# A change to a kernel

A Trainium2 kernel in Tile. Each change is traced through the code before it is run; then its result is given, and at the end why.

## The kernel

This version passes the check below. Parts that the changes do not touch are left out, as marked.

~~~python
from contextlib import ExitStack
import concourse.bass as bass
import concourse.bass_isa as bass_isa
import concourse.tile as tile
from concourse import mybir
from concourse.masks import make_identity
from concourse._compat import with_exitstack
F32 = mybir.dt.float32
AF = mybir.ActivationFunctionType
ALU = mybir.AluOpType
AX = mybir.AxisListType
PSUM = bass.MemoryType.PSUM
P = 128
# ... lines 14 to 38 left out
    out: bass.AP,
):
    nc = tc.nc
    B, T, D = x.shape
    NK, C = ctx_768.shape[1:]
    INNER = w_q.shape[1]
    H, HD = 16, 64
    FF = w1.shape[1]
    C2 = C - P
# ... lines 48 to 59 stand in the diff
    of = out.rearrange("b t d -> (b t) d")
# ... lines 61 to 68 stand in the diff
    xr = xf.rearrange("(i p) d -> p i d", p=P)
    rw_T = {n: const.tile([P, 2, D], F32, name=f"{n}_T") for n in ("Wk", "Wv", "Wr", "Wo")}
    bias_rows = const.tile([P, 3, D], F32, name="bias_rows")
    cols = const.tile([P, 5, 2], F32, name="cols")
# ... lines 73 to 79 stand in the diff
    def stats_of(pool, tiles, name):
        n = len(tiles)
        mv = pool.tile([P, n, 2], F32, tag="mv", name=f"mv_{name}")
        rstd = pool.tile([P, n], F32, tag="rstd", name=f"rstd_{name}")
        for k, i in enumerate(tiles):
            st = pool.tile([P, 6], F32, tag="st", name=f"st_{name}_{k}", bufs=4)
            nc.vector.bn_stats(st, x_sb[:, i, :])
            nc.vector.bn_aggr(mv[:, k, :], st)
        rstd_of(rstd, mv[:, :, 1])
        return mv, rstd
    rp = ctx.enter_context(tc.tile_pool(name="rw", bufs=1))
    with ExitStack() as st_b:
        with ExitStack() as st_a:
            kp = st_a.enter_context(tc.tile_pool(name="keys", bufs=2))
            cpool = st_a.enter_context(tc.tile_pool(name="ctx", bufs=1))
            ap = st_a.enter_context(tc.tile_pool(name="attn", bufs=1))
            dp = st_a.enter_context(
                tc.tile_pool(name="folded", bufs=1, space=bass.MemoryType.DRAM)
# ... lines 98 to 110 stand in the diff
                    n = (NB1, NBL)[k]
                    keys = slice(k * NB1 * BL, (k * NB1 + n) * BL)
                    for e in range(2):
                        a = 2 * k + e
                        for s in range(NS):
                            c0 = s * C2 + e * BL
                            nc.sync.dma_start(
                                c[a * BL : (a + 1) * BL, s, 0:n, :],
                                ctx_768[b, keys, c0 : c0 + BL].rearrange("(m q) r -> q m r", q=BL),
                            )
                return c
            def q_load(b):
                q = kp.tile([P, NS, H * T], F32, tag="q", name=f"q_{b}")
                for r0 in (0, C2):
                    nc.sync.dma_start(
                        q[r0 : r0 + C2, :, :],
                        q_dram[b // QB][b % QB].rearrange("(s p) n -> p s n", p=C2),
                    )
                return q
            TG = QB * T
# ... lines 131 to 141 stand in the diff
            def turned_x(tg, xn, sp, sps):
                xnT = sp.tile([P, 2, TG], F32, tag="xnT", name=f"xnT_{tg}", bufs=2)
                for c in range(2):
# ... lines 145 to 157 stand in the diff
                            xn = normed_x(tg + 1, sp)
# ... lines 159 to 165 stand in the diff
                        qTs.append(qT)
                        for k in range(2):
                            hp = 2 * g + k
                            pq = sps.tile([P, TG], F32, tag="ps", name=f"q_ps_{tg}_{hp}")
                            for c in range(2):
                                nc.tensor.matmul(
                                    pq,
                                    lhsT=wq_sb[:, c, hp * P : (hp + 1) * P],
                                    rhs=xnT[:, c, :],
# ... lines 175 to 177 left out
                            nc.scalar.activation(qT[:, k, :], pq, AF.Copy, scale=HD**-0.5)
                    if e == 1 and more:
                        following = turned_x(tg + 1, xn, sp, sps)
                    for g, qT in zip((2 * e, 2 * e + 1), qTs):
                        lo = sp.tile([P, QB, 4, T], F32, tag="q_lo", name=f"q_lo_{tg}_{g}", bufs=2)
                        for k in range(2):
                            pl = [
                                sps.tile([P, QB, T], F32, tag="f", name=f"ql_ps_{tg}_{g}_{k}_{o}", bufs=6)
                                for o in range(2)
                            ]
                            for o in range(2):
                                nc.tensor.matmul(
                                    pl[o],
                                    lhsT=wkT[o * HD : (o + 1) * HD, 2 * g + k, 0:P],
                                    rhs=qT[o * HD : (o + 1) * HD, k, :],
                                    start=True,
                                    stop=True,
                                )
                            nc.vector.tensor_copy(lo[:, :, 2 * k, :], pl[0])
                            nc.scalar.copy(lo[:, :, 2 * k + 1, :], pl[1])
                        ns = slice(4 * g * T, (4 * g + 4) * T)
                        nc.sync.dma_start(
# ... lines 200 to 205 stand in the diff
                            for o in range(2)
                        ]
                        for n in range(2):
                            for o in range(2):
                                nc.tensor.matmul(
                                    ph[o][n * C2 : (n + 1) * C2, :, :],
                                    lhsT=wkT[o * HD : (o + 1) * HD, 4 * e + 2 * n + k, P:C],
                                    rhs=qTs[n][o * HD : (o + 1) * HD, k, :],
                                    start=True,
                                    stop=True,
                                )
                        nc.vector.tensor_copy(hi[:, :, 2 * k, :], ph[0])
                        if e == 1 and not more:
                            nc.scalar.copy(hi[:, :, 2 * k + 1, :], ph[1])
                        else:
                            nc.vector.tensor_copy(hi[:, :, 2 * k + 1, :], ph[1])
                    for n in range(2):
                        ns = slice((8 * e + 4 * n) * T, (8 * e + 4 * n + 4) * T)
                        store = nc.sync.dma_start(
# ... lines 225 to 255 stand in the diff
                halves = [slice(n * INNER // 2, (n + 1) * INNER // 2) for n in range(2)]
                for n, ns in enumerate(halves):
                    nc.sync.dma_start(wk_lo[:, ns], w_kv[0:P, ns])
                    nc.sync.dma_start(wk_hi[:, ns], w_kv[P:C, ns])
                    if n == 0:
                        nc.sync.dma_start(x_sb[:, 0:2, :], xr[:, 0:2, :])
                        nc.sync.dma_start(x_sb[:, 2:4, :], xr[:, 2:4, :])
                for ns in halves:
# ... lines 264 to 269 stand in the diff
                    for k in range(2):
                        hp = 2 * g + k
                        nc.tensor.transpose(ps[:, k, 0:P], wk_lo[:, hp * P : (hp + 1) * P], ident)
                        nc.tensor.transpose(
                            ps[:, k, P:C], wk_hi[:, hp * P : (hp + 1) * P], ident[0:C2, 0:C2]
                        )
# ... lines 276 to 282 stand in the diff
            nats = {}
            aw = st_a.enter_context(tc.tile_pool(name="late", bufs=1))
            wv_lo = aw.tile([P, INNER], F32, name="wv_lo")
            wv_hi = aw.tile([P, INNER], F32, name="wv_hi")
            wo_sb = aw.tile([P, INNER // P, D], F32, name="wo_sb")
            def late_loads():
                nc.sync.dma_start(wv_lo, w_kv[0:P, INNER : 2 * INNER])
                for r0 in (0, C2):
                    nc.sync.dma_start(wv_hi[r0 : r0 + C2, :], w_kv[P:C, INNER : 2 * INNER])
                nc.sync.dma_start(wo_sb, w_out.rearrange("(c p) n -> p c n", p=P))
                tags = iter(("xn", "in_k", "in_v", "in_r", "e", "ev", "num", "den"))
                for n, w in (("Wk", Wk), ("Wv", Wv), ("Wr", Wr), ("Wo", Wo)):
                    nats[n] = [
                        rp.tile([P, D], F32, tag=next(tags), name=f"nat_{n}_{c}") for c in range(2)
# ... lines 297 to 310 left out
            ps_s = st_a.enter_context(tc.tile_pool(name="ps_s", bufs=2, space=PSUM))
            ps_o = st_a.enter_context(tc.tile_pool(name="ps_o", bufs=1, space=PSUM))
            def matmul(out, lhsT, rhs, start, stop):
                for o in range(2):
                    rs = slice(o * P // 2, (o + 1) * P // 2)
                    last = nc.tensor.matmul(
                        out[rs], lhsT=lhsT[:, rs], rhs=rhs, start=start, stop=stop,
                        skip_group_check=True,
                    )
                return last
            def bank(shape, name):
                return ps_m.tile(shape, F32, tag="m", name=name)
            def turn(n):
                ps = bank([P, 2, D], f"rw_ps_{n}")
                for hc in range(2):
                    for oc in range(2):
                        nc.tensor.transpose(
                            ps[:, hc, oc * P : (oc + 1) * P],
# ... lines 329 to 345 stand in the diff
                def norm(self):
                    i = self.i
                    mv, rstd = stats_of(rp, [i], f"ln2_{i}")
                    self.xn = rp.tile([P, D], F32, tag="xn", name=f"xn_ln2_{i}")
                    nc.vector.tensor_scalar(
                        self.xn, x_sb[:, i, :], mv[:, 0, 0:1], rstd[:, 0:1], ALU.subtract, ALU.mult
                    )
                def mix(self):
                    i = self.i
                    pt = bank([P, 2, 2, T], f"xT_ln2_{i}")
                    for c in range(2):
                        nc.tensor.transpose(pt[:, c, :, :], self.xn[:, c * P : (c + 1) * P], ident)
# ... lines 358 to 373 left out
                def proj(self, n, w):
                    ps = bank([P, 2, 2, T], f"{w}_ps_{self.i}")
# ... lines 376 to 385 left out
                def project(self):
                    i = self.i
                    shape = [P, 2, 2, T]
                    pk = self.proj(0, "Wk")
                    pv = self.proj(1, "Wv")
                    self.ek = rp.tile(shape, F32, tag="in_k", name=f"ek_{i}")
# ... lines 392 to 397 left out
                    self.ekv = rp.tile(shape, F32, tag="in_v", name=f"ekv_{i}")
                    self.ev = rp.tile(shape, F32, tag="ev", name=f"ev_{i}")
                    nc.vector.tensor_tensor(self.ekv, self.ek, pv, ALU.mult)
                    nc.vector.tensor_tensor(self.ev, self.e, pv, ALU.mult)
                def gate(self):
                    i = self.i
                    pr = self.proj(2, "Wr")
                    self.er = rp.tile([P, 2, 2, T], F32, tag="in_r", name=f"er_{i}")
                    nc.scalar.activation(self.er, pr, AF.Exp, scale=-1.0)
                def scan(self):
                    i = self.i
                    num = rp.tile([P, 2, 2, T], F32, tag="num", name=f"num_{i}")
                    den = rp.tile([P, 2, 2, T], F32, tag="den", name=f"den_{i}")
                    for acc, src in ((num, self.ekv), (den, self.ek)):
# ... lines 412 to 418 stand in the diff
                        nc.vector.tensor_tensor(
                            to[:, :, :, 1:T], to[:, :, :, 1:T], acc[:, :, :, 0 : T - 1], ALU.add
                        )
                    nc.vector.scalar_tensor_tensor(
                        self.e, self.er, 1.0, self.e, ALU.add, ALU.mult
                    )
                    nc.vector.reciprocal(self.e, self.e)
                    self.rw = rp.tile([P, 2, P], F32, tag="xn", name=f"rwv_{i}")
                    nc.vector.tensor_tensor(
                        self.rw, self.ev.rearrange("p c b t -> p c (b t)"),
                        self.e.rearrange("p c b t -> p c (b t)"), ALU.mult,
                    )
                def out(self):
                    i = self.i
                    py = bank([P, D], f"ry_{i}")
                    for c in range(2):
                        matmul(
                            py,
                            lhsT=self.rw[:, c, :],
                            rhs=rw_T["Wo"][:, c, :],
                            start=(c == 0),
                            stop=(c == 1),
                        )
                    nc.vector.tensor_tensor(x_sb[:, i, :], x_sb[:, i, :], py, ALU.add)
# ... lines 443 to 453 stand in the diff
                        for k in range(2):
                            rs = slice(k * C2, (k + 1) * C2)
                            nc.tensor.matmul(
                                ps[:, k, :],
                                lhsT=cT[rs, s, i * P : (i + 1) * P],
                                rhs=q[rs, s, js : js + HALF],
                                start=(s == 0),
                                stop=(s == NS - 1),
                            )
# ... lines 463 to 526 stand in the diff
                    nc.vector.transpose(turned, self.den.rearrange("p (k q) -> p k q", q=BL))
                    few = aw.tile([P, HALF // BL], F32, tag="few", name=f"few_{u}")
                    nc.vector.reciprocal(few, turned[:, :, 0])
                    self.rden = aw.tile([P, HALF // BL, BL], F32, tag="den", name=f"rden_{u}")
# ... lines 531 to 583 stand in the diff
                def vproj(self):
                    i = self.i
                    self.outT = aw.tile([P, NP, P], F32, tag="outT", name=f"outT_{i}")
                    for j in range(2):
                        pv = bank([P, NG, P], f"v_ps_{i}_{j}")
                        for g in range(NG):
                            for n, w in ((0, wv_lo), (1, wv_hi)):
                                for k in range(2):
                                    h = j * NP + 2 * g + k
                                    nc.tensor.matmul(
                                        pv[k * HD : (k + 1) * HD, g, :],
                                        lhsT=w[:, h * HD : (h + 1) * HD],
                                        rhs=self.oT[:, n, h, :],
                                        start=(n == 0),
                                        stop=(n == 1),
                                    )
                        nc.scalar.copy(self.outT[:, j * NG : (j + 1) * NG, :], pv)
                def yproj(self):
                    i = self.i
                    py = bank([P, D], f"y_ps_{i}")
                    for k in range(NP):
                        matmul(
                            py,
                            lhsT=self.outT[:, k, :],
                            rhs=wo_sb[:, k, :],
                            start=(k == 0),
                            stop=(k == NP - 1),
                        )
                    nc.vector.tensor_tensor(x_sb[:, i, :], x_sb[:, i, :], py, ALU.add)
                    nc.vector.tensor_tensor(
                        x_sb[:, i, :], x_sb[:, i, :], bias_rows[:, 0, :], ALU.add
# ... lines 615 to 629 stand in the diff
                    fill = {2: [out.yproj], 6: [older.out] if i else []}
                elif phase == 2 and i >= 0:
                    fill = {6: [mixer.mix]}
# ... lines 633 to 645 stand in the diff
                        q_tiles[b + 1] = q_load(b + 1)
                mb = max_all(u, mx)
                if u == 1:
                    with tc.issue_after(top.ins):
# ... lines 650 to 658 stand in the diff
                if j == 0 and 0 < b < B - 1:
                    cT_next = ctx_prep(b + 1)
                elif j == 1:
                    cT = cT_next
                if phase == 0 and i > 0:
                    older.scan()
                if phase == 0 and i >= 0:
# ... lines 666 to 672 stand in the diff
                    c_tiles[b] = ctx_load(b)
# ... lines 674 to 684 stand in the diff
            last.av_hi()
            last.out()
            older.scan()
            out.vproj()
            out.yproj()
        NB = 4
        TB = NT * P // NB
        TT = TB // P
        NF = FF // P
        wp = st_b.enter_context(tc.tile_pool(name="fw", bufs=1))
        fp = st_b.enter_context(tc.tile_pool(name="ff", bufs=2))
        pp_t = st_b.enter_context(tc.tile_pool(name="pp_t", bufs=1, space=PSUM))
        pp_m = st_b.enter_context(tc.tile_pool(name="pp_m", bufs=3, space=PSUM))
# ... lines 698 to 702 left out
        def normed(nb):
            tiles = [nb * TT + k for k in range(TT)]
            mv, rstd = stats_of(fp, tiles, f"ln3_{nb}")
            xn = fp.tile([P, TT, D], F32, tag="xn", name=f"xn_ln3_{nb}")
# ... lines 707 to 712 left out
            for c in range(2):
                pt = pp_t.tile([P, TB], F32, tag="t", name=f"xT_ln3_{nb}_{c}")
# ... lines 715 to 720 left out
        def ffn(nb, xT, between):
            hT = fp.tile([P, NF, TB], F32, tag="hT", name=f"hT_{nb}", bufs=1)
            for f in range(NF):
                ps = pp_m.tile([P, TB], F32, tag="mm", name=f"h_ps_{nb}_{f}")
# ... lines 725 to 787 left out
def kernel(**inputs):
# ... lines 789 to 795 left out
    for name in _INS:
        a = _np.ascontiguousarray(inputs[name])
        arrays[f"in_{name}_dram"] = a
        args.append(nc.dram_tensor(f"in_{name}_dram", a.shape, _mybir.dt.from_np(a.dtype), kind="ExternalInput").ap())
    for i, (shape, dtype) in enumerate(_OUTS):
        dt = _mybir.dt.from_np(_np.dtype(dtype))
        args.append(nc.dram_tensor(f"out_{i}_dram", shape, dt, kind="ExternalOutput").ap())
# ... lines 803 to 807 left out
~~~

## The check

Each version is built for the chip and then run in the instruction-level simulator with its race detector on. The run must end, and the outputs must be finite and agree with the reference within bounds. A version can fail by a data race, a semaphore race, a deadlock, NaN or inf, wrong values, a read of memory that it has not written, or a refusal by the build. The simulator fills memory that was never written with NaN and refuses most reads of bytes that still belong to an earlier tile. Tile gives a tile its slot at its first write; tiles of one tag take their slots in the order in which the code first writes them, while other ready work may be reordered; a deadlock over slots is found when the kernel is built.

## Change 1, to the kernel above

~~~diff
--- before.py
+++ after.py
@@ -48,12 +48,12 @@
     NT = B * T // P
     NP = H // 2
     KC = NK // P
-    KR = NK - KC * P
-    NCK = KC + 1
+    KR = NK - 1 - KC * P
+    HH = H // 4 * T
     NS = C // C2
     BL = 32
     NB1 = KC * P // 2 // BL
-    NBL = (NK - KC * P // 2) // BL
+    NBL = (NK - 1 - KC * P // 2) // BL
     KT = NBL * BL
     HALF = H // 2 * T
     xf = x.rearrange("b t d -> (b t) d")
@@ -61,8 +61,6 @@
     const = ctx.enter_context(tc.tile_pool(name="const", bufs=1))
     ident = const.tile([P, P], F32, name="ident")
     make_identity(nc, ident)
-    ones = const.tile([P, T], F32, name="ones")
-    nc.gpsimd.memset(ones, 1.0)
     root = const.tile([P, 4], F32, name="root")
     nc.gpsimd.memset(root, -0.5)
     x_sb = const.tile([P, NT, D], F32, name="x_sb")
@@ -73,7 +71,11 @@
     b1_sb = const.tile([P, FF // P], F32, name="b1_sb")
     omm = const.tile([P, 3, 2], F32, name="omm")
     td = const.tile([P, 2], F32, name="td")
-    td_rows = const.tile([P, 2, T], F32, name="td_rows")
+    cod = const.tile([P, 2, B], F32, name="cod")
+    nc.gpsimd.memset(cod[C2:P, 1, :], 0.0)
+    rows = [const.tile([P, 2 * P], F32, name=f"rows_{k}") for k in range(2)]
+    for r in rows:
+        nc.gpsimd.memset(r[:, C : 2 * P], 0.0)
     def rstd_of(dst, var):
         nc.vector.tensor_scalar(dst, var, EPS, None, ALU.add)
         nc.gpsimd.tensor_tensor(dst, dst, root[:, 0 : dst.shape[1]], ALU.pow)
@@ -98,13 +100,25 @@
             )
             QB = 8
             q_dram = [dp.tile([QB, C, H * T], F32, name=f"q_dram_{g}") for g in range(B // QB)]
+            o_dram = [dp.tile([H, QB, QB * T], F32, name=f"o_dram_{g}") for g in range(B // QB)]
+            def odd_load(u):
+                b, j = divmod(u, 2)
+                k = b % QB
+                odd = ap.tile([P, H // 2, T], F32, tag="odd", name=f"odd_{u}", bufs=2)
+                src = o_dram[b // QB][j * H // 2 : (j + 1) * H // 2, k, k * T : (k + 1) * T]
+                nc.sync.dma_start(odd, src.partition_broadcast(P))
+                return odd.rearrange("p h t -> p (h t)")
             def ctx_load(b):
-                c = cpool.tile([P, NCK, C], F32, tag="c", name=f"c_{b}")
+                c = cpool.tile([P, KC, C], F32, tag="c", name=f"c_{b}")
                 nc.sync.dma_start(
                     c[:, 0:KC, :], ctx_768[b, 0 : KC * P, :].rearrange("(c p) d -> p c d", p=P)
                 )
-                nc.sync.dma_start(c[0:KR, KC, :], ctx_768[b, KC * P : NK, :])
                 return c
+            def rows_load(b):
+                for r0 in (0, C2):
+                    nc.sync.dma_start(
+                        rows[b % 2][r0 : r0 + KR, 0:C], ctx_768[b, KC * P : NK - 1, :]
+                    )
             def blocks_load(b):
                 c = cpool.tile([P, NS, NBL, BL], F32, tag="cb", name=f"cb_{b}")
                 for k in range(2):
@@ -131,11 +145,14 @@
             NX = TG // P
             def normed_x(tg, sp):
                 mv, rstd = stats_of(sp, [tg * NX + k for k in range(NX)], f"ln1_{tg}")
-                xn = sp.tile([P, NX, D], F32, tag="xn", name=f"xn_{tg}")
+                xn = [
+                    rp.tile([P, D], F32, tag=tag, name=f"xn_{tg}_{tag}")
+                    for tag in ("in_k", "in_v", "in_r", "ev")
+                ]
                 for k in range(NX):
                     i = tg * NX + k
                     nc.vector.tensor_scalar(
-                        xn[:, k, :], x_sb[:, i, :], mv[:, k, 0:1], rstd[:, k : k + 1],
+                        xn[k], x_sb[:, i, :], mv[:, k, 0:1], rstd[:, k : k + 1],
                         ALU.subtract, ALU.mult,
                     )
                 return xn
@@ -145,13 +162,54 @@
                     pt = sps.tile([P, TG], F32, tag="ps", name=f"xnT_ps_{tg}_{c}")
                     for k in range(NX):
                         nc.tensor.transpose(
-                            pt[:, k * P : (k + 1) * P], xn[:, k, c * P : (c + 1) * P], ident
+                            pt[:, k * P : (k + 1) * P], xn[k][:, c * P : (c + 1) * P], ident
                         )
                     copied = nc.vector.tensor_copy(xnT[:, c, :], pt)
                 return xnT, copied
-            def queries(tg, xnT, copied, sp, sps, wq_sb, wkT, room):
+            def last_keys(codn, wk_lo, wk_hi, kodT, sps):
+                pc = sps.tile([P, 2, B], F32, tag="ps", name="cod_ps")
+                nc.tensor.transpose(pc[:, 0, :], codn[:, 0:P], ident[0:B, 0:B])
+                nc.tensor.transpose(pc[0:C2, 1, :], codn[:, P:C], ident[0:B, 0:B])
+                nc.vector.tensor_copy(cod[:, 0, :], pc[:, 0, :])
+                nc.vector.tensor_copy(cod[0:C2, 1, :], pc[0:C2, 1, :])
+                pk = sps.tile([P, NP, B], F32, tag="ps", name="kod_ps")
+                for n, w, rs in ((0, wk_lo, slice(0, P)), (1, wk_hi, slice(0, C2))):
+                    for hp in range(NP):
+                        nc.tensor.matmul(
+                            pk[:, hp, :],
+                            lhsT=w[:, hp * P : (hp + 1) * P],
+                            rhs=cod[rs, n, :],
+                            start=(n == 0),
+                            stop=(n == 1),
+                            skip_group_check=True,
+                        )
+                nc.vector.tensor_copy(kodT, pk)
+            def odd_scores(tg, e, kodT, qTs, od, sps):
+                po = [
+                    sps.tile([P, TG], F32, tag="f", name=f"odd_ps_{tg}_{e}_{o}", bufs=6)
+                    for o in range(2)
+                ]
+                for k in range(4):
+                    for o in range(2):
+                        nc.tensor.matmul(
+                            po[o][k * B : (k + 1) * B, :],
+                            lhsT=kodT[o * HD : (o + 1) * HD, 4 * e + k, :],
+                            rhs=qTs[k // 2][o * HD : (o + 1) * HD, k % 2, :],
+                            start=True,
+                            stop=True,
+                        )
+                nc.vector.tensor_copy(od[:, 0, :], po[0])
+                nc.scalar.copy(od[:, 1, :], po[1])
+                for k in range(4):
+                    r0 = k * B + tg * QB
+                    h0 = 8 * e + 2 * k
+                    nc.sync.dma_start(
+                        o_dram[tg][h0 : h0 + 2].rearrange("o b n -> b o n"), od[r0 : r0 + QB]
+                    )
+            def queries(tg, xnT, copied, sp, sps, wq_sb, wkT, room, kodT, codn, wk_lo, wk_hi, spare):
                 more = tg + 1 < B // QB
                 following = None, None
+                all_q = []
                 for e in range(NP // 4):
                     if e == 0 and more:
                         with tc.issue_after(copied.ins):
@@ -159,7 +217,7 @@
                     hi = sp.tile([P, QB, 4, T], F32, tag="q_hi", name=f"q_hi_{tg}_{e}", bufs=2)
                     qTs = []
                     for g in (2 * e, 2 * e + 1):
-                        slot = (tg * NP // 2 + g) % 6
+                        slot = (tg * NP // 2 + g) % 5
                         qT = room[1][:, slot * 2 * TG : (slot + 1) * 2 * TG].rearrange(
                             "p (k t) -> p k t", k=2
                         )
@@ -200,6 +258,7 @@
                             q_dram[tg][:, 0:P, ns].rearrange("b p n -> p b n"),
                             lo.rearrange("p b h t -> p b (h t)"),
                         )
+                    all_q.append(qTs)
                     for k in range(2):
                         ph = [
                             sps.tile([P, QB, T], F32, tag="f", name=f"qh_ps_{tg}_{e}_{k}_{o}", bufs=6)
@@ -225,31 +284,38 @@
                             q_dram[tg][:, P:C, ns].rearrange("b p n -> p b n"),
                             hi[n * C2 : (n + 1) * C2].rearrange("p b h t -> p b (h t)"),
                         )
+                    if e == 1 and tg == 0:
+                        last_keys(codn, wk_lo, wk_hi, kodT, sps)
+                    if e == 1:
+                        for n in range(2):
+                            odd_scores(tg, n, kodT, all_q[n], spare[n], sps)
                 return following, store
             def ctx_prep(b):
                 c = b_tiles[b]
-                cT = kp.tile([P, NS, KT + 1], F32, tag="cT", name=f"cT_{b}")
-                with nc.allow_non_contiguous_dma(reason="one key"):
-                    nc.sync.dma_start(
-                        cT[C2:P, :, KT : KT + 1],
-                        ctx_768[b, NK - 1 : NK, :].rearrange("n (s p) -> p s n", p=C2),
-                    )
+                cT = kp.tile([P, NS, KT], F32, tag="cT", name=f"cT_{b}")
                 for s in range(NS):
                     nc.vector.transpose(cT[:, s, 0 : NB1 * BL], c[:, s, 0:NB1, :])
                 nc.vector.transpose(cT[C2:P, :, NB1 * BL : KT], c[C2:P, :, NB1:NBL, :])
-                nc.sync.dma_start(cT[0:C2, :, NB1 * BL : KT + 1], cT[C2:P, :, NB1 * BL : KT + 1])
+                nc.sync.dma_start(cT[0:C2, :, NB1 * BL : KT], cT[C2:P, :, NB1 * BL : KT])
                 return cT
             with tc.tile_pool(name="setup", bufs=1) as sp, tc.tile_pool(
                 name="setup_ps", bufs=2, space=PSUM
             ) as sps:
                 room = [
-                    ap.tile([P, NCK * HALF], F32, tag="s_sb", name=f"room_{k}", bufs=2)
+                    ap.tile([P, KC * HALF], F32, tag="s_sb", name=f"room_{k}", bufs=2)
                     for k in range(2)
                 ]
-                sizes = [INNER, INNER, 2 * INNER, NP * C]
-                at = [sum(sizes[:k]) for k in range(5)]
-                wk_lo, wk_hi, wq_sb, wkT = [room[0][:, at[k] : at[k + 1]] for k in range(4)]
-                wk_hi = wk_hi[0:C2]
+                sizes = [INNER, INNER, 2 * INNER, NP * C, NP * B, C]
+                at = [sum(sizes[:k]) for k in range(7)]
+                wk_lo, wk_hi, wq_sb, wkT, kodT, codn = [
+                    room[0][:, at[k] : at[k + 1]] for k in range(6)
+                ]
+                wk_hi, codn = wk_hi[0:C2], codn[0:B]
+                kodT = kodT.rearrange("p (h b) -> p h b", b=B)
+                spare = [
+                    ap.tile([P, 2, TG], F32, tag="m2", name="spare"),
+                    room[1][:, 5 * 2 * TG :].rearrange("p (o t) -> p o t", o=2),
+                ]
                 wq_sb = wq_sb.rearrange("p (c n) -> p c n", c=2)
                 wkT = wkT.rearrange("p (h c) -> p h c", c=C)
                 wqr = w_q.rearrange("(c p) n -> p c n", p=P)
@@ -264,6 +330,7 @@
                     nc.sync.dma_start(wq_sb[:, :, ns], wqr[:, :, ns])
                 for n in range(4, NT, 4):
                     nc.sync.dma_start(x_sb[:, n : n + 4, :], xr[:, n : n + 4, :])
+                nc.sync.dma_start(codn, ctx_768[:, NK - 1, :])
                 b_tiles = {0: blocks_load(0)}
                 for g in range(NP // 2):
                     ps = sps.tile([P, 2, C], F32, tag="ps", name=f"wkT_ps_{g}")
@@ -276,7 +343,7 @@
                     nc.scalar.copy(wkT[:, 2 * g : 2 * g + 2, :], ps)
                 turned = turned_x(0, normed_x(0, sp), sp, sps)
                 for tg in range(B // QB):
-                    turned, store = queries(tg, *turned, sp, sps, wq_sb, wkT, room)
+                    turned, store = queries(tg, *turned, sp, sps, wq_sb, wkT, room, kodT, codn, wk_lo, wk_hi, spare)
                     if tg == 1:
                         q_tiles = {0: q_load(0)}
                         cT = ctx_prep(0)
@@ -329,17 +396,13 @@
                             nats[n][oc][:, hc * P : (hc + 1) * P],
                             ident,
                         )
-                nc.scalar.copy(rw_T[n], ps)
+                return nc.scalar.copy(rw_T[n], ps)
             def decay(ins):
                 with tc.issue_after(ins.ins):
                     nc.vector.tensor_scalar(omm, cols[:, 2:5, :], -1.0, 1.0, ALU.mult, ALU.add)
                     nc.vector.tensor_scalar(td, cols[:, 0, :], 1.0, None, ALU.mult)
                     nc.scalar.activation(td, td, AF.Exp)
                     nc.scalar.activation(td, td, AF.Exp, scale=-1.0)
-                    for c in range(2):
-                        nc.vector.tensor_scalar(
-                            td_rows[:, c, :], ones, td[:, c : c + 1], None, ALU.mult
-                        )
             class Mixing:
                 def __init__(self, i):
                     self.i = i
@@ -412,7 +475,7 @@
                         for c in range(2):
                             for b in range(2):
                                 nc.vector.tensor_tensor_scan(
-                                    acc[:, c, b, :], td_rows[:, c, :], src[:, c, b, :],
+                                    acc[:, c, b, :], td[:, c : c + 1].to_broadcast([P, T]), src[:, c, b, :],
                                     0.0, ALU.mult, ALU.add,
                                 )
                     for to, acc in ((self.ev, num), (self.e, den)):
@@ -443,11 +506,32 @@
                     nc.vector.tensor_tensor(
                         x_sb[:, i, :], x_sb[:, i, :], bias_rows[:, 1, :], ALU.add
                     )
-            def scores(u, cT, q, hooks):
+            def rest_scores(b, cT, q):
+                rest = ap.tile([P, 2, HH], F32, tag="rest", name=f"rest_{b}", bufs=2)
+                ps = ps_s.tile([P, 2, HALF], F32, tag="s", name=f"rest_ps_{b}")
+                for s in range(NS):
+                    for k in range(2):
+                        rs = slice(k * C2, (k + 1) * C2)
+                        for o in range(2):
+                            n0 = k * HALF + o * HH
+                            nc.tensor.matmul(
+                                ps[o * KR : (o + 1) * KR, k, 0:HH],
+                                lhsT=cT[rs, s, NB1 * BL : KT],
+                                rhs=q[rs, s, n0 : n0 + HH],
+                                start=(s == 0),
+                                stop=(s == NS - 1),
+                                skip_group_check=True,
+                            )
+                nc.scalar.copy(rest, ps[:, :, 0:HH])
+                return rest
+            def with_rest(op, whole, rest):
+                for o in range(2):
+                    rs, ns = slice(o * KR, (o + 1) * KR), slice(o * HH, (o + 1) * HH)
+                    nc.vector.tensor_tensor(whole[rs, ns], whole[rs, ns], rest[rs], op)
+            def scores(u, cT, q, rest, odd, hooks):
                 js = u % 2 * HALF
-                s_sb = ap.tile([P, NCK, HALF], F32, tag="s_sb", name=f"s_sb_{u}", bufs=2)
+                s_sb = ap.tile([P, KC, HALF], F32, tag="s_sb", name=f"s_sb_{u}", bufs=2)
                 m2 = ap.tile([P, 2, HALF], F32, tag="m2", name=f"m2_{u}")
-                mx = ap.tile([P, HALF], F32, tag="mx", name=f"mx_{u}")
                 for i in range(KC // 2):
                     ps = ps_s.tile([P, 2, HALF], F32, tag="s", name=f"s_ps_{u}_{i}")
                     for s in range(NS):
@@ -463,64 +547,57 @@
                     copied = nc.scalar.copy(s_sb[:, 2 * i : 2 * i + 2, :], ps)
                     if i == 1:
                         nc.vector.tensor_tensor(m2, s_sb[:, 0:2, :], s_sb[:, 2:4, :], ALU.max)
+                        with_rest(ALU.max, m2[:, 0, :], rest)
                     elif i > 1:
                         nc.vector.tensor_tensor(m2, m2, s_sb[:, 2 * i : 2 * i + 2, :], ALU.max)
+                    if i == 4:
+                        nc.vector.tensor_tensor(m2[:, 1, :], m2[:, 1, :], odd, ALU.max)
                     with tc.issue_after(copied.ins):
                         for hook in hooks.get(i, ()):
                             hook()
-                HH = HALF // 2
-                ps = ps_s.tile([P, 2, HALF], F32, tag="s", name=f"s_ps_{u}_r")
-                for s in range(NS):
-                    for k in range(2):
-                        rs = slice(k * C2, (k + 1) * C2)
-                        nc.tensor.matmul(
-                            ps[0:KR, k, 0:HH],
-                            lhsT=cT[rs, s, NB1 * BL : KT + 1],
-                            rhs=q[rs, s, js + k * HH : js + (k + 1) * HH],
-                            start=(s == 0),
-                            stop=(s == NS - 1),
-                        )
-                nc.scalar.copy(
-                    s_sb[0:KR, KC, :].rearrange("p (k n) -> p k n", k=2), ps[0:KR, :, 0:HH]
-                )
-                nc.vector.tensor_tensor(mx, m2[:, 0, :], m2[:, 1, :], ALU.max)
-                top = nc.vector.tensor_tensor(
-                    mx[0:KR, :], mx[0:KR, :], s_sb[0:KR, KC, :], ALU.max
-                )
-                return s_sb, mx, top
+                top = nc.vector.tensor_tensor(m2[:, 0, :], m2[:, 0, :], m2[:, 1, :], ALU.max)
+                return s_sb, m2[:, 0, :], top
             NG = HALF // P
             def max_all(u, mx):
                 mb = ap.tile([P, HALF], F32, tag="mb", name=f"mb_{u}")
                 nc.gpsimd.partition_all_reduce(mb, mx, P, bass_isa.ReduceOp.max)
                 return mb
-            def exps(s_sb, mb):
-                def part(s, rows):
-                    m = mb[rows]
-                    if len(s.shape) == 3:
-                        m = m.unsqueeze(1).to_broadcast([P, 4, HALF])
+            def exps(s_sb, rest, odd, mb):
+                def left():
+                    for o in range(2):
+                        rs = slice(o * KR, (o + 1) * KR)
+                        nc.vector.tensor_tensor(
+                            rest[rs], rest[rs], mb[rs, o * HH : (o + 1) * HH], ALU.subtract
+                        )
+                    nc.scalar.activation(rest, rest, AF.Exp)
+                def part(s):
+                    m = mb.unsqueeze(1).to_broadcast([P, 4, HALF])
                     nc.vector.tensor_tensor(s, s, m, ALU.subtract)
                     nc.scalar.activation(s, s, AF.Exp)
-                parts = [(s_sb[:, i : i + 4, :], slice(0, P)) for i in range(0, KC, 4)]
-                parts.append((s_sb[0:KR, KC, :], slice(0, KR)))
-                return [lambda a=a: part(*a) for a in parts]
+                def single():
+                    nc.gpsimd.tensor_tensor(odd, odd, mb, ALU.subtract)
+                    nc.scalar.activation(odd, odd, AF.Exp)
+                parts = [lambda i=i: part(s_sb[:, i : i + 4, :]) for i in range(0, KC, 4)]
+                return [left] + parts + [single]
             class Half:
-                def __init__(self, u, s_sb, ctx, oT):
-                    self.u, self.s_sb, self.oT = u, s_sb, oT
-                    self.ctx = ctx
-                    self.at = [c % 2 * (KC // 2) + c // 2 for c in range(KC)] + [KC]
+                def __init__(self, u, s_sb, rest, odd, ctx, outs):
+                    self.u, self.s_sb, self.odd, self.outs = u, s_sb, odd, outs
+                    self.rest, self.ctx = rest, ctx
+                    self.rows = rows[u // 2 % 2]
+                    self.at = [c % 2 * (KC // 2) + c // 2 for c in range(KC)]
                 def total(self):
                     u, p = self.u, self.s_sb
                     t2 = aw.tile([P, 2, HALF], F32, tag="t2", name=f"t2_{u}")
-                    self.sum = aw.tile([P, HALF], F32, tag="sum", name=f"sum_{u}")
                     nc.vector.tensor_tensor(t2, p[:, 0:2, :], p[:, 2:4, :], ALU.add)
+                    with_rest(ALU.add, t2[:, 0, :], self.rest)
                     for i in range(2, KC // 2):
                         nc.vector.tensor_tensor(t2, t2, p[:, 2 * i : 2 * i + 2, :], ALU.add)
-                    nc.vector.tensor_tensor(self.sum, t2[:, 0, :], t2[:, 1, :], ALU.add)
-                    nc.vector.tensor_tensor(
-                        self.sum[0:KR, :], self.sum[0:KR, :], p[0:KR, KC, :], ALU.add
-                    )
+                    nc.gpsimd.tensor_tensor(t2[:, 0, :], t2[:, 0, :], t2[:, 1, :], ALU.add)
                     self.den = aw.tile([P, HALF], F32, tag="den", name=f"den_{u}")
-                    nc.gpsimd.partition_all_reduce(self.den, self.sum, P, bass_isa.ReduceOp.add)
+                    nc.gpsimd.partition_all_reduce(
+                        self.den, t2[:, 0, :], P, bass_isa.ReduceOp.add
+                    )
+                    nc.gpsimd.tensor_tensor(self.den, self.den, self.odd, ALU.add)
                 def inverse(self):
                     u = self.u
                     turned = aw.tile([P, HALF // BL, BL], F32, tag="turned", name=f"turned_{u}")
@@ -531,53 +608,63 @@
                     nc.vector.transpose(
                         self.rden, few.unsqueeze(2).to_broadcast([P, HALF // BL, BL])
                     )
+                def left(self, k):
+                    for sums, r, c0 in ((self.po, k, 0), (self.ph, 1 - k, P)):
+                        rs = slice(r * KR, (r + 1) * KR)
+                        nc.tensor.matmul(
+                            sums[:, r * HH : (r + 1) * HH],
+                            lhsT=self.rows[rs, c0 : c0 + P],
+                            rhs=self.rest[rs],
+                            start=(k == 0),
+                            stop=(k == 1),
+                            skip_group_check=True,
+                        )
                 def av_lo(self, fill):
                     self.po = ps_o.tile([P, HALF], F32, tag="o_lo", name=f"o_lo_{self.u}")
-                    for c in range(NCK):
-                        n = P if c < KC else KR
-                        done = matmul(
-                            self.po,
-                            lhsT=self.ctx[0:n, self.at[c], 0:P],
-                            rhs=self.s_sb[0:n, c, :],
-                            start=(c == 0),
-                            stop=(c == NCK - 1),
-                        )
+                    self.ph = ps_o.tile([P, HALF], F32, tag="o_hi", name=f"o_hi_{self.u}")
+                    self.left(0)
+                    for c in range(KC):
+                        for ns in (slice(0, HH), slice(HH, HALF)) if c == 0 else (slice(0, HALF),):
+                            done = matmul(
+                                self.po[:, ns],
+                                lhsT=self.ctx[:, self.at[c], 0:P],
+                                rhs=self.s_sb[:, c, ns],
+                                start=(c == 0 and ns.start == HH),
+                                stop=False,
+                            )
                         with tc.issue_after(done.ins):
                             for work in fill.get(c, ()):
                                 work()
                 def av_hi(self):
-                    self.ph = ps_o.tile([P, HALF], F32, tag="o_hi", name=f"o_hi_{self.u}")
-                    for c in range(KC):
-                        o = c % 2
-                        nc.tensor.matmul(
-                            self.ph[o * C2 : (o + 1) * C2, :],
-                            lhsT=self.ctx[:, self.at[c], P:C],
-                            rhs=self.s_sb[:, c, :],
-                            start=(c < 2),
-                            stop=False,
-                            skip_group_check=True,
-                        )
-                    for o in range(2):
-                        cs = slice(o * HALF // 2, (o + 1) * HALF // 2)
-                        nc.tensor.matmul(
-                            self.ph[o * C2 : (o + 1) * C2, cs],
-                            lhsT=self.ctx[0:KR, KC, P:C],
-                            rhs=self.s_sb[0:KR, KC, cs],
-                            start=False,
-                            stop=True,
-                            skip_group_check=True,
-                        )
+                    for c0 in range(0, KC, 2):
+                        for ns in (slice(0, HH), slice(HH, HALF)) if c0 == 0 else (slice(0, HALF),):
+                            for o in range(2):
+                                nc.tensor.matmul(
+                                    self.ph[o * C2 : (o + 1) * C2, ns],
+                                    lhsT=self.ctx[:, self.at[c0 + o], P:C],
+                                    rhs=self.s_sb[:, c0 + o, ns],
+                                    start=(c0 == 0 and ns.start == 0 and ns.stop == HH),
+                                    stop=False,
+                                    skip_group_check=True,
+                                )
                 def out(self):
                     u = self.u
-                    j = u % 2
-                    ts = slice(u // 2 % 2 * T, (u // 2 % 2 + 1) * T)
+                    b, j = divmod(u, 2)
+                    self.left(1)
+                    i = u // 4
+                    if u % 4 == 0:
+                        oT = aw.tile([P, 2, H, P], F32, tag="oT", name=f"oT_{i}")
+                        self.outs[i] = Out(i, oT)
+                    ts = slice(b % 2 * T, (b % 2 + 1) * T)
+                    odd = self.odd.rearrange("p (h t) -> p h t", t=T)
+                    rden = self.rden.rearrange("p (h k) q -> p h (k q)", k=T // BL)
                     for n, src in ((0, self.po), (1, self.ph)):
-                        dst = self.oT[:, n, j * NP : (j + 1) * NP, ts]
-                        src = src.rearrange("p (h t) -> p h t", t=T)
-                        nc.vector.tensor_tensor(
-                            dst, src, self.rden.rearrange("p (h k) q -> p h (k q)", k=T // BL),
-                            ALU.mult,
-                        )
+                        dst = self.outs[i].oT[:, n, j * NP : (j + 1) * NP, ts]
+                        nc.vector.scalar_tensor_tensor(
+                            dst, odd, cod[:, n, b : b + 1],
+                            src.rearrange("p (h t) -> p h t", t=T), ALU.mult, ALU.add,
+                        )
+                        nc.vector.tensor_tensor(dst, dst, rden, ALU.mult)
             class Out:
                 def __init__(self, i, oT):
                     self.i, self.oT = i, oT
@@ -615,15 +702,24 @@
                     )
             c_tiles = {}
             last = None
+            before = None
+            rest = None
             outs = [None] * NT
             mixers = [Mixing(i) for i in range(NT)]
             for u in range(2 * B):
                 b, j = divmod(u, 2)
                 phase, i = (u - 5) % 4, (u - 5) // 4
+                if j == 0:
+                    rest = rest_scores(b, cT, q_tiles[b])
+                    rows_load(b)
+                if before is not None:
+                    before.out()
+                odd = odd_load(u)
                 out, mixer, older = outs[max(i, 0)], mixers[max(i, 0)], mixers[max(i - 1, 0)]
                 fill = {}
                 if u == 2:
-                    fill = {c: [lambda n=n: turn(n)] for c, n in zip((2, 5, 8, 11), nats)}
+                    fill = {c: [lambda n=n: turned_w.append(turn(n))] for c, n in zip((0, 1, 3, 4), nats)}
+                    turned_w = []
                 elif u == 3:
                     fill = {6: [lambda: decay(top)]}
                 elif phase == 1 and i >= 0:
@@ -633,13 +729,13 @@
                 elif phase == 3 and i >= 0:
                     fill = {3: [mixer.project], 9: [mixer.gate]}
                 if u == 1:
-                    hooks = {3: parts[0:1], 4: parts[1:2], 5: parts[2:]}
+                    hooks = {3: parts[0:2], 4: parts[2:3], 5: parts[3:]}
                 elif last is not None:
                     hooks = {3: [last.inverse]}
                     last.total()
                 else:
                     hooks = {}
-                s_sb, mx, top = scores(u, cT, q_tiles[b], hooks)
+                s_sb, mx, top = scores(u, cT, q_tiles[b], rest[:, j, :], odd, hooks)
                 if j == 0 and b + 1 < B:
                     with tc.issue_after(store.ins):
                         b_tiles[b + 1] = blocks_load(b + 1)
@@ -650,9 +746,10 @@
                         cT_next = ctx_prep(1)
                 if last is not None:
                     last.av_lo(fill)
-                parts = exps(s_sb, mb)
-                for part in parts if u else ():
-                    part()
+                parts = exps(s_sb, rest[:, j, :], odd, mb)
+                with tc.issue_after(turned_w[-1].ins) if u == 2 else ExitStack():
+                    for part in parts if u else ():
+                        part()
                 if u == 1:
                     last.total()
                     last.inverse()
@@ -666,7 +763,6 @@
                     out.vproj()
                 if last is not None:
                     last.av_hi()
-                    last.out()
                 if phase == 1 and i >= 0:
                     mixer.norm()
                 if j == 0:
@@ -674,11 +770,10 @@
                 if u == 0:
                     with tc.issue_after(store.ins):
                         late_loads()
-                if u % 4 == 0:
-                    oT = aw.tile([P, 2, H, P], F32, tag="oT", name=f"oT_{u // 4}")
-                    outs[u // 4] = Out(u // 4, oT)
-                last = Half(u, s_sb, c_tiles[b], oT)
+                before = last
+                last = Half(u, s_sb, rest[:, j, :], odd, c_tiles[b], outs)
             older, mixer, out = mixers[NT - 2], mixers[NT - 1], outs[NT - 1]
+            before.out()
             last.total()
             last.inverse()
             last.av_lo({3: [older.project], 9: [older.gate]})
~~~

### Trace

1. The diff, in order.
 - Constants: KR, NBL and HH change; `ones` and `td_rows` go; `cod` and two `rows` tiles arrive.
 - Loads: `o_dram`, `odd_load` (tag "odd", 2 slots) and `rows_load`; `c` shrinks to KC chunks.
 - `normed_x`: four rp tiles, tags in_k, in_v, in_r, ev.
 - `last_keys` (PSUM tag "ps") and `odd_scores` (tag "f"); qT slots become 5; `kodT`, `codn` and `spare` sit in rooms and tag m2.
 - `cT` loses one column. `turn` returns its copy; `decay` is shorter; the scan takes a broadcast `td`.
 - `rest_scores` (tag "s") and `with_rest`; `scores` without the tail and `mx`.
 - `exps`, `Half.total`, `left`, `av_lo`, `av_hi`, `out`: banks o_lo and o_hi.
 - Main loop: `before`, a later `out()`, `turned_w`.

2. Sizes. `with C2 = C - P`, `NS = C // C2` and paired row halves, the code fits C=192, C2=64, NS=3, T=64 and D=256. The hook and fill indices fit KC=12, and the row halves of `rest` need KR=64, so NK=1601. Then NB1=24, NBL=26, KT=832, and `cT[.., NB1*BL:KT]` has 64 columns, which is KR. HALF=512, HH=256. The outputs `po[o][k * B : (k + 1) * B, :]` fill 128 partitions at quadrant starts when B=32. The exact inputs are left out, but all these fit together.

3. Rooms. The sizes 1024+1024+2048+1536+256+192 = 6080 fit `KC * HALF` = 6144. In `room[1]`, five slots of 1024 end at 5120 and `spare[1]` takes the last 1024. `spare[0]` has the shape of m2. Does a qT slot overlap `spare[1]`? `% 5` keeps slots at 0 to 4, so it does not. `skip` of NCK also shrinks s_sb by 2 KiB per slot, `mx` and `sum` go, and odd and rest add 4 KiB each; the growth is small.

4. `normed_x`. NX = 512/128 = 4, one tag each, one slot each. The tiles for tg+1 are first written after the transposes of tg were issued in `turned_x`, so the slot release comes from earlier work. The `nats` tiles come after the setup. This closes.

5. `odd_scores` and `odd_load`. Heads: h0 = 8e+2k plus o matches hp = 4e+k, and `qTs[k // 2][.., k % 2, :]` is the same hp. Rows r0 = k·32+tg·8 hold batches tg·8 to tg·8+7. `odd_load` picks batch k and tokens k·T, the right diagonal block. `o_dram` is written for all tg in setup before any `odd_load`.

6. `last_keys`, the accumulation. `pk` is [P, 8, 32] fp32, 1 KiB, one bank. The loops are n outside and hp inside, with `start=(n == 0)`. First trip: n=0, hp=0 writes columns 0 to 31 with start and sets their bits. Does the next start leave those bits alone? The Trainium skill (PSUM page) says that a first matmul clears the written-bits of the whole 2 KiB bank on the quadrants it writes, whichever bytes it writes. So hp=1 clears the bits of hp=0, and so on. After hp=7 only columns 224 to 255 have their bits set. At n=1, hp=0 has `start=False` on clear bits and overwrites. For hp 0 to 6 the product over channels 0 to 127 is lost; only hp=7 adds. `kodT` is therefore wrong for 14 of 16 heads. `skip_group_check=True` removes the group check's objection to interleaved groups. This fault touches one key in 1601, so its effect on the output alone could be small.

7. `av_lo`, the same question on o_lo, [P, 512], exactly one bank. Trace:
 - `left(0)`: `sums[:, 0:256]` with `start=(k == 0)` true, all four quadrants; bits set on columns 0 to 255.
 - c=0, ns=0:256: start false, adds chunk 0. Correct so far.
 - c=0, ns=256:512: `start=(c == 0 and ns.start == HH)` is true. `matmul` issues it for rows 0 to 63 and 64 to 127, so the bits of the bank are cleared on every quadrant, columns 0 to 255 included; only 256 to 511 are set.
 - c=1, all 512 columns, start false: columns 256 to 511 add; columns 0 to 255 have clear bits and are overwritten.
 The rest keys and the 128 keys of chunk 0 vanish from columns 0 to 255, four of the half's eight heads. Chunks 2 to 11 then add onto chunk 1. `left(1)` adds columns 256 to 511 correctly. The loss is 192 of 1601 keys in the numerator, while `total` keeps all of them in the denominator.

8. `av_hi`, bank o_hi. `left(0)` writes `r = 1`, columns 256 to 511, with start. Then c0=0, ns=0:256 has start true for o=0 and o=1, clearing both row halves' bits in columns 256 to 511. The next ns=256:512, start false, overwrites what `left(0)` put there. The 64 rest keys are lost for those heads in the upper channels. Columns 0 to 255 survive and take `left(1)` later.

9. `rest_scores` for contrast. Starts at s=0 go to bank k and rows o·64 to o·64+63: four different bank-by-quadrant groups. No start clears another group. This one is right.

10. Slots in the main loop. `before.out()` at u finishes Half(u-2) before `odd_load(u)` reuses its odd slot, and before `av_lo` of Half(u-1) takes o_lo. `rest_b` takes the slot of rest_{b-2}, last read by Half(2b-3).out at u=2b-1. `den` and `rden` share one slot; den of Half(u-1) is written after `before.out()` read rden of Half(u-2). `rows[b % 2]` alternates. No cycle appears.

11. `turned_w` is filled by `av_lo(fill)` at u=2, before `turned_w[-1].ins` is read; the edge runs from earlier work to later. `outs[0]` is made in Half(0).out at u=2, ahead of `out.vproj` use at u=5. `cod[C2:P, 1, :]` and `rows[.., C:]` are zeroed, so `out` and `left` read written bytes. GpSimd operands in `total` and `single` are all SBUF, as it must be without PSUM access.

12. Weighing. Nothing found stops the build or orders accesses badly. Steps 6, 7 and 8 are certain on every schedule, since TensorE writes in program order. Step 6 is met first, but step 7 decides: about 12% of the keys are missing from half the heads' numerators, finite and without any error raised. The forecast is wrong values. What remains open is whether the check's bounds would absorb the loss, or whether written-bits are followed per element instead of per bank.

Verdict before the run: it gives wrong values (chance of passing: 21 in 100).

### Result

The version failed with a data race.

~~~text
PsumBankConflict: PSUM bank conflict (core 0): PE WRITE(o_lo_0_1197) and the earlier PE WRITE(o_lo_0_1197) both use PSUM bank 6, partitions 0-31, and nothing orders them: the earlier instruction is PE instruction #407 and engine PE is only synchronized with PE instructions through #406. PSUM collision: two Tensor Engine matmuls from different row tiles (stationary operands at SBUF partitions 0 and 64, tiling mode 64x128) write the same PSUM bank quadrant (partitions 0-127 and 0-127) without ordering. The PE array runs different row tiles of one tiling mode concurrently; on trn2 this is NRT error 1004 (PSUM_COLLISION) at 4 or more fp32 columns per matmul and silently wrong sums at 1-2 columns.
Prior Instruction I-1199 :  PE Matmult wait:S[Activation_49]>=90 out=[dt.float32@o_lo_0_1197_set:[[512, 128], [1, 256]]] in=[dt.float32@rest_0_990_set:[[512, 64], [1, 256]], dt.float32@rows_0_77_set:[[256, 64], [1, 128]]] start_tensor_calc=True stop_tensor_calc=False tile_size=(64, 128) tile_position=(0, 0) 
Current Instruction I-1287 :  PE Matmult out=[dt.float32@o_lo_0_1197_set+256:[[512, 128], [1, 256]]] in=[dt.float32@rest_0_990_set+32768:[[512, 64], [1, 256]], dt.float32@rows_0_77_set+16384:[[256, 64], [1, 128]]] start_tensor_calc=False stop_tensor_calc=True tile_size=(64, 128) tile_position=(64, 0)  update:S[PE_49]+=43
~~~

## Trying a fix

The message names two writes of bank 6 through `o_lo_0`: I-1199 at position (0, 0), columns 0 to 255, and I-1287 at (64, 0), columns 256 to 511. They are `left(0)` and `left(1)`: `rs = slice(r * KR, (r + 1) * KR)` sends both row tiles into one bank. No wait orders PE behind its #407, as Tile adds only queue order. `left(1)` does the same to `o_hi`. A repair must keep each half's rest keys on one row tile. Placing j on partitions, and head columns along the row, does so without space or banks; the next half comes after `out` reads the bank. One full-width start then also cures steps 7 and 8; step 6's repeated starts in `pk` need one start.

~~~diff
--- before.py
+++ after.py
@@ -180,5 +180,5 @@
                             lhsT=w[:, hp * P : (hp + 1) * P],
                             rhs=cod[rs, n, :],
-                            start=(n == 0),
+                            start=(n == 0 and hp == 0),
                             stop=(n == 1),
                             skip_group_check=True,
@@ -514,5 +514,5 @@
                         rs = slice(k * C2, (k + 1) * C2)
                         for o in range(2):
-                            n0 = k * HALF + o * HH
+                            n0 = o * HALF + k * HH
                             nc.tensor.matmul(
                                 ps[o * KR : (o + 1) * KR, k, 0:HH],
@@ -524,9 +524,10 @@
                             )
                 nc.scalar.copy(rest, ps[:, :, 0:HH])
-                return rest
-            def with_rest(op, whole, rest):
-                for o in range(2):
-                    rs, ns = slice(o * KR, (o + 1) * KR), slice(o * HH, (o + 1) * HH)
-                    nc.vector.tensor_tensor(whole[rs, ns], whole[rs, ns], rest[rs], op)
+                return rest.rearrange("p k n -> p (k n)")
+            def rest_rows(u):
+                return slice(u % 2 * KR, (u % 2 + 1) * KR)
+            def with_rest(op, whole, rest, u):
+                rs = rest_rows(u)
+                nc.vector.tensor_tensor(whole[rs], whole[rs], rest[rs], op)
             def scores(u, cT, q, rest, odd, hooks):
                 js = u % 2 * HALF
@@ -548,5 +549,5 @@
                     if i == 1:
                         nc.vector.tensor_tensor(m2, s_sb[:, 0:2, :], s_sb[:, 2:4, :], ALU.max)
-                        with_rest(ALU.max, m2[:, 0, :], rest)
+                        with_rest(ALU.max, m2[:, 0, :], rest, u)
                     elif i > 1:
                         nc.vector.tensor_tensor(m2, m2, s_sb[:, 2 * i : 2 * i + 2, :], ALU.max)
@@ -563,12 +564,9 @@
                 nc.gpsimd.partition_all_reduce(mb, mx, P, bass_isa.ReduceOp.max)
                 return mb
-            def exps(s_sb, rest, odd, mb):
+            def exps(u, s_sb, rest, odd, mb):
                 def left():
-                    for o in range(2):
-                        rs = slice(o * KR, (o + 1) * KR)
-                        nc.vector.tensor_tensor(
-                            rest[rs], rest[rs], mb[rs, o * HH : (o + 1) * HH], ALU.subtract
-                        )
-                    nc.scalar.activation(rest, rest, AF.Exp)
+                    rs = rest_rows(u)
+                    nc.vector.tensor_tensor(rest[rs], rest[rs], mb[rs], ALU.subtract)
+                    nc.scalar.activation(rest[rs], rest[rs], AF.Exp)
                 def part(s):
                     m = mb.unsqueeze(1).to_broadcast([P, 4, HALF])
@@ -590,5 +588,5 @@
                     t2 = aw.tile([P, 2, HALF], F32, tag="t2", name=f"t2_{u}")
                     nc.vector.tensor_tensor(t2, p[:, 0:2, :], p[:, 2:4, :], ALU.add)
-                    with_rest(ALU.add, t2[:, 0, :], self.rest)
+                    with_rest(ALU.add, t2[:, 0, :], self.rest, u)
                     for i in range(2, KC // 2):
                         nc.vector.tensor_tensor(t2, t2, p[:, 2 * i : 2 * i + 2, :], ALU.add)
@@ -609,13 +607,13 @@
                         self.rden, few.unsqueeze(2).to_broadcast([P, HALF // BL, BL])
                     )
-                def left(self, k):
-                    for sums, r, c0 in ((self.po, k, 0), (self.ph, 1 - k, P)):
-                        rs = slice(r * KR, (r + 1) * KR)
+                def left(self):
+                    rs = rest_rows(self.u)
+                    for sums, c0 in ((self.po, 0), (self.ph, P)):
                         nc.tensor.matmul(
-                            sums[:, r * HH : (r + 1) * HH],
+                            sums,
                             lhsT=self.rows[rs, c0 : c0 + P],
                             rhs=self.rest[rs],
-                            start=(k == 0),
-                            stop=(k == 1),
+                            start=True,
+                            stop=False,
                             skip_group_check=True,
                         )
@@ -623,14 +621,13 @@
                     self.po = ps_o.tile([P, HALF], F32, tag="o_lo", name=f"o_lo_{self.u}")
                     self.ph = ps_o.tile([P, HALF], F32, tag="o_hi", name=f"o_hi_{self.u}")
-                    self.left(0)
+                    self.left()
                     for c in range(KC):
-                        for ns in (slice(0, HH), slice(HH, HALF)) if c == 0 else (slice(0, HALF),):
-                            done = matmul(
-                                self.po[:, ns],
-                                lhsT=self.ctx[:, self.at[c], 0:P],
-                                rhs=self.s_sb[:, c, ns],
-                                start=(c == 0 and ns.start == HH),
-                                stop=False,
-                            )
+                        done = matmul(
+                            self.po,
+                            lhsT=self.ctx[:, self.at[c], 0:P],
+                            rhs=self.s_sb[:, c, :],
+                            start=False,
+                            stop=(c == KC - 1),
+                        )
                         with tc.issue_after(done.ins):
                             for work in fill.get(c, ()):
@@ -638,18 +635,16 @@
                 def av_hi(self):
                     for c0 in range(0, KC, 2):
-                        for ns in (slice(0, HH), slice(HH, HALF)) if c0 == 0 else (slice(0, HALF),):
-                            for o in range(2):
-                                nc.tensor.matmul(
-                                    self.ph[o * C2 : (o + 1) * C2, ns],
-                                    lhsT=self.ctx[:, self.at[c0 + o], P:C],
-                                    rhs=self.s_sb[:, c0 + o, ns],
-                                    start=(c0 == 0 and ns.start == 0 and ns.stop == HH),
-                                    stop=False,
-                                    skip_group_check=True,
-                                )
+                        for o in range(2):
+                            nc.tensor.matmul(
+                                self.ph[o * C2 : (o + 1) * C2, :],
+                                lhsT=self.ctx[:, self.at[c0 + o], P:C],
+                                rhs=self.s_sb[:, c0 + o, :],
+                                start=False,
+                                stop=(c0 == KC - 2),
+                                skip_group_check=True,
+                            )
                 def out(self):
                     u = self.u
                     b, j = divmod(u, 2)
-                    self.left(1)
                     i = u // 4
                     if u % 4 == 0:
@@ -736,5 +731,5 @@
                 else:
                     hooks = {}
-                s_sb, mx, top = scores(u, cT, q_tiles[b], rest[:, j, :], odd, hooks)
+                s_sb, mx, top = scores(u, cT, q_tiles[b], rest, odd, hooks)
                 if j == 0 and b + 1 < B:
                     with tc.issue_after(store.ins):
@@ -747,5 +742,5 @@
                 if last is not None:
                     last.av_lo(fill)
-                parts = exps(s_sb, rest[:, j, :], odd, mb)
+                parts = exps(u, s_sb, rest, odd, mb)
                 with tc.issue_after(turned_w[-1].ins) if u == 2 else ExitStack():
                     for part in parts if u else ():
@@ -772,5 +767,5 @@
                         late_loads()
                 before = last
-                last = Half(u, s_sb, rest[:, j, :], odd, c_tiles[b], outs)
+                last = Half(u, s_sb, rest, odd, c_tiles[b], outs)
             older, mixer, out = mixers[NT - 2], mixers[NT - 1], outs[NT - 1]
             before.out()
~~~

Each half now writes both sum banks from one row tile, and the next half's other row tile waits for the Vector reads in `out`. `rest` keeps its size, and `rest_scores` keeps row tile k on bank k. One start per bank leaves every later write adding. The risk is a second fault beyond the point where the run stopped, such as the broadcast operand of the scan, or coarser ordering between the two row halves of `rest`. A pass is likelier than not. Chance of passing: 77 in 100.

The patched version passed the check.

The run confirms that the patched version passes the simulator's check; it was not run on a chip. The starts in `pk`, `o_lo` and `o_hi` were not tested alone. This cures the fault: a half's rest keys use one row tile. It gives up the pairing of two row tiles on two banks in `left`. "One start per bank leaves every later write adding" is false for `pk`: at n=0, hp 1 to 7 overwrite clear bits. "A repair must keep each half's rest keys on one row tile" is too strict: a semaphore order between the two writes, or a bank for each row tile, would also meet the rule. "Each half now writes both sum banks from one row tile" holds for the rest keys only, since the chunks use all 128 rows.

## Why change 1 failed

The PSUM page of the Trainium skill gives the deciding rule: different row tiles may not access one bank at the same time, and software must order them. Before the change the rest keys of both banks lay from partition 0. Whether a chip would be harmed is unclear: the error is for true overlap, yet 41 matmuls, 40 with 128 rows, stand between this pair, and matmuls start and complete in program order.

The trace in hindsight. Step 12 went wrong: "Nothing found stops the build or orders accesses badly". No step looked at row tiles. Step 7 followed `left` only for written-bits, and step 12 used "TensorE writes in program order" only to call those faults certain, without asking whether queue order is enough between row tiles. Its "`left(1)` adds columns 256 to 511 correctly" holds for the bits alone, since that is the write at which the run stopped. Step 12's "step 7 decides" is false as well: the row tiles decided. Step 9 passed `rest_scores` on bits alone; what also makes it safe is that row half k has bank k to itself.

The flag faults of steps 6, 7 and 8 agree with the PSUM page, and no run shows their effect on the output. The patched version has none of them: `start=(n == 0 and hp == 0)` in `last_keys`, and `start=False` for every chunk in `av_lo` and `av_hi`, leaving one start per bank in `left`. Step 3's "`skip` of NCK" names nothing in the printed code.

To carry over. When matmuls with stationary slices of fewer than 128 rows write the same quadrant of one PSUM bank, check the SBUF start partition of each slice. Otherwise give them separate banks or one row tile.
